# Splitting the last batch of the row sort (scales, bins, ranks, places) into two batches across the vector, tensor and DMA-issuing programs

A Trainium2 kernel in raw Bass, reviewed for correctness before it was run.

## The reference

~~~python
import numpy as np
import jax
import jax.numpy as jnp
def _softmax(x, axis=-1):
    return jax.nn.softmax(x, axis=axis)
def _gelu(x):
    return jax.nn.gelu(x, approximate=True)
def _silu(x):
    return jax.nn.silu(x)
def _sigmoid(x):
    return jax.nn.sigmoid(x)
def _layernorm(x, axis=-1, eps=1e-05):
    m = jnp.mean(x, axis=axis, keepdims=True)
    v = jnp.var(x, axis=axis, keepdims=True)
    return (x - m) / jnp.sqrt(v + eps)
def _scatter_add(tgt, idx, src, axis=0):
    return tgt.at[idx].add(src)
def _segment_sum(src, seg, n):
    return jax.ops.segment_sum(src, seg, n)
kernel_name = 'mk_gnn_ffn_d2_gnn_r8_4d6b20'
def setup_inputs(seed: int=0):
    np.random.seed(seed)
    _w = jnp.asarray
    def _rec_inputs():
        import jax
        import jax.numpy as jnp
        _gk = jax.random.key(seed)
        x = -0.0002117 + 1 * jax.random.normal(jax.random.fold_in(_gk, 1), (1250, 512), jnp.float32)
        _s = jax.random.randint(jax.random.fold_in(_gk, 2), (10000,), 0, 1250, jnp.int32)
        _d = jax.random.randint(jax.random.fold_in(_gk, 3), (10000,), 0, 1250, jnp.int32)
        _loop = jnp.arange(1250, dtype=jnp.int32)
        src = jnp.concatenate([_s, _d, _loop])
        dst = jnp.concatenate([_d, _s, _loop])
        _o = jnp.argsort(dst, stable=True)
        src = src[_o]
        dst = dst[_o]
        return (x, src, dst)
    x, src, dst = _rec_inputs()
    def _L0_gnn_setup():
        import jax, jax.numpy as jnp
        import numpy as np
        N = 6250
        E = 100000
        D = 512
        def _gcn_conv(x, edge_index, W, b):
            n = x.shape[0]
            xw = x @ W.T
            loop = jnp.arange(n, dtype=edge_index.dtype)
            row = jnp.concatenate([edge_index[0], loop])
            col = jnp.concatenate([edge_index[1], loop])
            deg = jax.ops.segment_sum(jnp.ones_like(row, dtype=xw.dtype), col, num_segments=n)
            dinv = jnp.where(deg > 0, jax.lax.rsqrt(deg), 0.0)
            norm = dinv[row] * dinv[col]
            msgs = norm[:, None] * xw[row]
            out = jax.ops.segment_sum(msgs, col, num_segments=n)
            return out + b
        def _batch_norm(h, gamma, beta, eps=1e-05):
            mean = jnp.mean(h, axis=0)
            var = jnp.var(h, axis=0)
            return (h - mean) * jax.lax.rsqrt(var + eps) * gamma + beta
        key = jax.random.key(seed)
        k1, k2, k3, k4, k5, k6 = jax.random.split(key, 6)
        x = jax.random.normal(k1, (N, D), dtype=jnp.float32)
        edge_index = jax.random.randint(k2, (2, E), 0, N, dtype=jnp.int64)
        W = jax.random.normal(k3, (D, D), dtype=jnp.float32) * (1.0 / np.sqrt(D))
        b = jnp.zeros((D,), dtype=jnp.float32)
        gamma = jnp.ones((D,), dtype=jnp.float32)
        beta = jnp.zeros((D,), dtype=jnp.float32)
        return {'x': x, 'edge_index': edge_index, 'W': W, 'b': b, 'gamma': gamma, 'beta': beta}
    _L0_gnn_all = _L0_gnn_setup()
    _L0_gnn_in = {k: v for k, v in _L0_gnn_all.items() if k in ('W', 'b', 'gamma', 'beta')}
    del _L0_gnn_all
    def _L0_ffn_setup():
        import jax, jax.numpy as jnp
        import numpy as np
        from jax import lax
        N_HEADS = 8
        D_KEYS = 128
        HALF = D_KEYS // 2
        N_KEYS = 256
        TOP_K = 8
        D_MODEL = 512
        def _forward(queries, Wq, bq, keys, w_down, w_up):
            N, T, D = queries.shape
            x = queries.reshape(-1, D)
            q = (x @ Wq + bq).reshape(-1, N_HEADS, D_KEYS)
            q1, q2 = (q[..., :HALF], q[..., HALF:])
            s1 = jnp.einsum('bhc,hnc->bhn', q1, keys[:, 0])
            s2 = jnp.einsum('bhc,hnc->bhn', q2, keys[:, 1])
            s1t, i1 = lax.top_k(s1, TOP_K)
            s2t, i2 = lax.top_k(s2, TOP_K)
            all_scores = (s1t[..., :, None] + s2t[..., None, :]).reshape(-1, N_HEADS, TOP_K * TOP_K)
            all_idx = (i1[..., :, None] * N_KEYS + i2[..., None, :]).reshape(-1, N_HEADS, TOP_K * TOP_K)
            scores, best = lax.top_k(all_scores, TOP_K)
            indices = jnp.take_along_axis(all_idx, best, axis=-1)
            w_d = w_down[indices]
            w_u = w_up[indices]
            inner = jnp.einsum('bd,bhkd->bhk', x, w_d)
            vals = jax.nn.relu(inner) * jax.nn.softmax(scores, axis=-1)
            out = jnp.einsum('bhk,bhkd->bd', vals, w_u)
            return out.reshape(N, T, D)
        key = jax.random.key(seed)
        ks = jax.random.split(key, 6)
        N, T = (2, 1024)
        queries = jax.random.normal(ks[0], (N, T, D_MODEL), dtype=jnp.float32)
        Wq = jax.random.normal(ks[1], (D_MODEL, N_HEADS * D_KEYS), dtype=jnp.float32) / np.sqrt(D_MODEL)
        bq = jnp.zeros((N_HEADS * D_KEYS,), dtype=jnp.float32)
        bound = 1.0 / np.sqrt(HALF)
        keys = jax.random.uniform(ks[2], (N_HEADS, 2, N_KEYS, HALF), dtype=jnp.float32, minval=-bound, maxval=bound)
        w_down = jax.random.normal(ks[3], (N_KEYS * N_KEYS, D_MODEL), dtype=jnp.float32) * 0.02
        w_up = jax.random.normal(ks[4], (N_KEYS * N_KEYS, D_MODEL), dtype=jnp.float32) * 0.02
        return {'queries': queries, 'Wq': Wq, 'bq': bq, 'keys': keys, 'w_down': w_down, 'w_up': w_up}
    _L0_ffn_all = _L0_ffn_setup()
    _L0_ffn_in = {k: v for k, v in _L0_ffn_all.items() if k in ('Wq', 'bq', 'keys', 'w_down', 'w_up')}
    del _L0_ffn_all
    def _L1_gnn_setup():
        import jax, jax.numpy as jnp
        import numpy as np
        N_NODES = 6250
        N_EDGES = 100000
        D = 512
        key = jax.random.key(seed)
        k1, k2, k3, k4 = jax.random.split(key, 4)
        x = jax.random.normal(k1, (N_NODES, D), dtype=jnp.float32)
        W = jax.random.normal(k2, (D, D), dtype=jnp.float32) * (1.0 / np.sqrt(D))
        b = jnp.zeros((D,), dtype=jnp.float32)
        src = jax.random.randint(k3, (N_EDGES,), 0, N_NODES, dtype=jnp.int32)
        dst = jax.random.randint(k4, (N_EDGES,), 0, N_NODES, dtype=jnp.int32)
        return {'x': x, 'W': W, 'b': b, 'src': src, 'dst': dst}
    _L1_gnn_all = _L1_gnn_setup()
    _L1_gnn_in = {k: v for k, v in _L1_gnn_all.items() if k in ('W', 'b')}
    del _L1_gnn_all
    def _L1_ffn_setup():
        import jax, jax.numpy as jnp
        import numpy as np
        BINS = jnp.array([-1.5, -1.0, -0.5, 0.0, 0.5, 1.0, 1.5], dtype=jnp.float32)
        N_BINS = BINS.shape[0] + 1
        INDEX = 0
        key = jax.random.key(seed)
        k1, k2 = jax.random.split(key)
        x = jax.random.normal(k1, (8, 512, 512), dtype=jnp.float32)
        W = jax.random.normal(k2, (N_BINS, 512, 512), dtype=jnp.float32) * 0.02
        return {'x': x, 'W': W}
    _L1_ffn_all = _L1_ffn_setup()
    _L1_ffn_in = {k: v for k, v in _L1_ffn_all.items() if k in ('W',)}
    del _L1_ffn_all
    return {'x': x, 'src': src, 'dst': dst, 'L0_gnn_W': _L0_gnn_in['W'], 'L0_gnn_b': _L0_gnn_in['b'], 'L0_gnn_gamma': _L0_gnn_in['gamma'], 'L0_gnn_beta': _L0_gnn_in['beta'], 'L0_ffn_Wq': _L0_ffn_in['Wq'], 'L0_ffn_bq': _L0_ffn_in['bq'], 'L0_ffn_keys': _L0_ffn_in['keys'], 'L0_ffn_w_down': _L0_ffn_in['w_down'], 'L0_ffn_w_up': _L0_ffn_in['w_up'], 'L1_gnn_W': _L1_gnn_in['W'], 'L1_gnn_b': _L1_gnn_in['b'], 'L1_ffn_W': _L1_ffn_in['W']}
def reference(x, src, dst, L0_gnn_W, L0_gnn_b, L0_gnn_gamma, L0_gnn_beta, L0_ffn_Wq, L0_ffn_bq, L0_ffn_keys, L0_ffn_w_down, L0_ffn_w_up, L1_gnn_W, L1_gnn_b, L1_ffn_W):
    import jax
    import jax.numpy as jnp
    def _L0_gnn_ref(x, edge_index, W, b, gamma, beta):
        import jax, jax.numpy as jnp
        import numpy as np
        N = 6250
        E = 100000
        D = 512
        def _gcn_conv(x, edge_index, W, b):
            n = x.shape[0]
            xw = x @ W.T
            loop = jnp.arange(n, dtype=edge_index.dtype)
            row = jnp.concatenate([edge_index[0], loop])
            col = jnp.concatenate([edge_index[1], loop])
            deg = jax.ops.segment_sum(jnp.ones_like(row, dtype=xw.dtype), col, num_segments=n)
            dinv = jnp.where(deg > 0, jax.lax.rsqrt(deg), 0.0)
            norm = dinv[row] * dinv[col]
            msgs = norm[:, None] * xw[row]
            out = jax.ops.segment_sum(msgs, col, num_segments=n)
            return out + b
        def _batch_norm(h, gamma, beta, eps=1e-05):
            mean = jnp.mean(h, axis=0)
            var = jnp.var(h, axis=0)
            return (h - mean) * jax.lax.rsqrt(var + eps) * gamma + beta
        identity = x
        h = _gcn_conv(x, edge_index, W, b)
        h = _batch_norm(h, gamma, beta)
        h = jax.nn.gelu(h, approximate=False)
        return h + identity
    def _L0_ffn_ref(queries, Wq, bq, keys, w_down, w_up):
        import jax, jax.numpy as jnp
        import numpy as np
        from jax import lax
        N_HEADS = 8
        D_KEYS = 128
        HALF = D_KEYS // 2
        N_KEYS = 256
        TOP_K = 8
        D_MODEL = 512
        def _forward(queries, Wq, bq, keys, w_down, w_up):
            N, T, D = queries.shape
            x = queries.reshape(-1, D)
            q = (x @ Wq + bq).reshape(-1, N_HEADS, D_KEYS)
            q1, q2 = (q[..., :HALF], q[..., HALF:])
            s1 = jnp.einsum('bhc,hnc->bhn', q1, keys[:, 0])
            s2 = jnp.einsum('bhc,hnc->bhn', q2, keys[:, 1])
            s1t, i1 = lax.top_k(s1, TOP_K)
            s2t, i2 = lax.top_k(s2, TOP_K)
            all_scores = (s1t[..., :, None] + s2t[..., None, :]).reshape(-1, N_HEADS, TOP_K * TOP_K)
            all_idx = (i1[..., :, None] * N_KEYS + i2[..., None, :]).reshape(-1, N_HEADS, TOP_K * TOP_K)
            scores, best = lax.top_k(all_scores, TOP_K)
            indices = jnp.take_along_axis(all_idx, best, axis=-1)
            w_d = w_down[indices]
            w_u = w_up[indices]
            inner = jnp.einsum('bd,bhkd->bhk', x, w_d)
            vals = jax.nn.relu(inner) * jax.nn.softmax(scores, axis=-1)
            out = jnp.einsum('bhk,bhkd->bd', vals, w_u)
            return out.reshape(N, T, D)
        return _forward(queries, Wq, bq, keys, w_down, w_up)
    def _L1_gnn_ref(x, W, b, src, dst):
        import jax, jax.numpy as jnp
        import numpy as np
        N_NODES = 6250
        N_EDGES = 100000
        D = 512
        N = x.shape[0]
        ones = jnp.ones(src.shape[0], dtype=x.dtype)
        deg_out = jnp.clip(jax.ops.segment_sum(ones, src, num_segments=N), 1.0)
        deg_in = jnp.clip(jax.ops.segment_sum(ones, dst, num_segments=N), 1.0)
        h = x * (deg_out ** (-0.5))[:, None]
        agg = jax.ops.segment_sum(h[src], dst, num_segments=N)
        agg = agg * (deg_in ** (-0.5))[:, None]
        return agg @ W + b
    def _L1_ffn_ref(x, W):
        import jax, jax.numpy as jnp
        import numpy as np
        BINS = jnp.array([-1.5, -1.0, -0.5, 0.0, 0.5, 1.0, 1.5], dtype=jnp.float32)
        N_BINS = BINS.shape[0] + 1
        INDEX = 0
        y = x[..., INDEX]
        mem = jnp.sum(y[..., None] > BINS, axis=-1)
        B, T, D = x.shape
        xf = x.reshape(B * T, D)
        memf = mem.reshape(B * T)
        out = jnp.zeros((B * T, W.shape[-1]), dtype=x.dtype)
        for k in range(N_BINS):
            sel = (memf == k)[:, None].astype(x.dtype)
            out = out + sel * (xf @ W[k])
        return out.reshape(B, T, W.shape[-1])
    edge_index = jnp.stack([src, dst])
    x = x + _L0_gnn_ref(_layernorm(x, axis=-1), edge_index, L0_gnn_W, L0_gnn_b, L0_gnn_gamma, L0_gnn_beta)
    x = x + _L0_ffn_ref(_layernorm(x, axis=-1)[None], L0_ffn_Wq, L0_ffn_bq, L0_ffn_keys, L0_ffn_w_down, L0_ffn_w_up)[0]
    x = x + _L1_gnn_ref(_layernorm(x, axis=-1), L1_gnn_W, L1_gnn_b, src, dst)
    x = x + _L1_ffn_ref(_layernorm(x, axis=-1)[None], L1_ffn_W)[0]
    return x
_drawn_inputs = setup_inputs
def setup_inputs(seed=0):
    import zlib
    import numpy as np
    out = dict(_drawn_inputs(seed))
    spreads = {'L0_gnn_b': (0.0, 0.8),
     'L0_gnn_gamma': (1.0, 0.2),
     'L0_gnn_beta': (0.0, 0.1),
     'L0_ffn_bq': (0.0, 0.8),
     'L1_gnn_b': (0.0, 0.1)}
    factors = {'L0_ffn_Wq': 4.656, 'L0_ffn_keys': 4.636, 'L0_ffn_w_down': 4.707, 'L0_ffn_w_up': 4.154}
    for name, (base, spread) in spreads.items():
        noise = np.random.default_rng([zlib.crc32(name.encode()), seed]).standard_normal(out[name].shape)
        drawn = base * np.exp(spread * noise) if base else spread * noise
        out[name] = jnp.asarray(drawn.astype(out[name].dtype))
    for name, factor in factors.items():
        out[name] = (out[name] * factor).astype(out[name].dtype)
    return out
~~~

## The kernel before

This version passed the check below.

Parts that the change does not touch are left out, as marked.

~~~python
from contextlib import ExitStack
import numpy as np
import concourse.bass as bass
from concourse import mybir
F32 = mybir.dt.float32
F16 = mybir.dt.float16
I32 = mybir.dt.int32
I16 = mybir.dt.int16
U32 = mybir.dt.uint32
ALU = mybir.AluOpType
ACT = mybir.ActivationFunctionType
AX = mybir.AxisListType
P = 128
N = 1250
D = 512
E = 21250
NT = -(-N // P)
NPAD = NT * P
LAST = N - (NT - 1) * P
FT = D // P
H = 8
NK = 256
HK = H * 8
EPS = 1e-5
SPAN = 2 * P
NS = -(-E // SPAN)
TAIL = E - (NS - 1) * SPAN
NO_NODE = 4096
FAR = 1000.0
NOWHERE = 8192.0
EVEN = (NS - 1) // 16 * 16
LAST_EVEN = LAST // 16 * 16
WIN = 32
NW = NPAD // WIN
CODES = NT * WIN
FIXED = 2
KEYS = 2 * (NS + FIXED)
BLOCK = 44
TABLE = 4 * BLOCK
CHUNKS = [(0, 512), (512, 512), (1024, N - 1024)]
SPANS = [(0, 256), (256, 256), (512, 256), (768, 256), (1024, N - 1024)]
PARTS = [(c0, n, o) for c0, n in SPANS for o in range(FT)]
EARLY = (len(SPANS) - 1) * FT
HALVES = {9 + i: (i // 2, i % 2) for i in range(2 * EARLY)}
PART_AFTER = {w: p for w, (p, half) in HALVES.items() if half}
TILES_OF = [2, 4, 6, 8, NT]
ORDER = ["x0", "x1", "x2", "x3", "x4", "w0", "x5", "w1", "x6", "hist", "w2", "degs", "x7", "w3", "x8", "w4", "x9", "w5"]
SUMMED = {"x2": (0, 2), "x3": (2, 4), "w0": (4, 6), "w1": (6, 8), "x6": (8, NT)}
LATE = 8
BATCH = 8
BITS = 7
DEGREES = [(0, 512, 20), (512, 512, 36), (1024, NPAD - 1024, NW)]
FOUR_BANKS = 10
GS = 2
SHARES = 2
COPIED_AHEAD = 2
NG = HK // GS
RING = 10
SPARE = P - LAST
HELD = -(-LAST // SPARE)
WIDTH = -(-HK // (HELD + 1))
OWN = HELD * WIDTH
GUESTS = HK - OWN
NG_LAST = OWN // GS
GROUPS = (NT - 1) * NG + NG_LAST
DB = 4
BINS = 8
ROW = D + 3
ID0 = 2000.0
EARLY_TILES, XR, PER_ROUND = 7, 7, 3
LATE_AT = XR - PER_ROUND
MOST = (NPAD + BINS * (P - 1)) // P
FIRST_ROUND = 1
ROUNDS = FIRST_ROUND + -(-(MOST - EARLY_TILES) // PER_ROUND)
FEWEST = FIRST_ROUND + -(-(NT - EARLY_TILES) // PER_ROUND)
SLOTS = EARLY_TILES + (ROUNDS - FIRST_ROUND) * PER_ROUND
PLACES = BINS * NT + PER_ROUND
BATCHES = [(0, 4), (4, 7), (7, NT)]
SCALES_AFTER = {4: 0, 7: 1}
PLACED_AFTER = {5: 0, 8: 1}
CLEARS = -(-PLACES * ROW // NPAD)
WIDE = [(0, 512), (512, 512), (1024, NPAD - 1024)]
NU = NT
class Places:
    def __init__(self, y_stats, y_inv, y_norm, y_copy, y_keep, queries, q_lag, scores, s_lag, m_lag, sums):
        self.y_stats, self.y_root, self.y_inv, self.y_norm, self.y_flip = y_stats, y_stats, y_inv, y_norm, y_norm
        self.y_copy, self.y_keep = y_copy, y_keep
        self.queries, self.q_copy = queries, [q + q_lag for q in queries]
        self.scores = scores
        self.s_copy = [s + s_lag for s in scores]
        self.maxes = [s + s_lag + m_lag for s in scores]
        self.finds = [s + s_lag + m_lag + 1 for s in scores]
        self.sums, self.best, self.place, self.codes = sums, sums + 1, sums + 2, sums + 3
        self.match, self.rows, self.index, self.exps, self.softmax = sums + 4, sums + 5, sums + 6, sums + 5, sums + 11
STEADY = Places(-36, -32, -32, -28, 2, [8 * c - 28 for c in range(4)], 4, [4 * h - 24 for h in range(H)], 4, 3, 13)
LATER = {2 + 3 * i: 4 + i for i in range(NT - 4)}
W1_MEANS, W1_CENTRED, LATER_ADD = NG + 3, NG + 6, 3
FIRST = Places(-6, -4, -3, -1, 1, [0, 2, 6, 8], 1, [2 * h + 2 for h in range(H)], 1, 1, 19)
FINAL = Places(-36, -32, -32, -28, 2, [8 * c - 28 for c in range(4)], 4, [4 * h - 24 for h in range(H)], 4, 3, 13)
FINAL.codes, FINAL.match, FINAL.rows, FINAL.index = 15, 16, 16, 17
TABLES, ROUTES, ROUTED, HOSTS, LAST_HOST = 1, 4, 7, 12, 28
GATHER, GATHERED, WEIGHT, WEIGHTED = 18, 20, 25, 27
SECOND = Places(-28, -23, -21, -18, 2, [-16, -12, -8, -4], 4, [2 * h - 8 for h in range(H)], 3, 2, 14)
def at_search(i, g):
    return [(i + a, FINAL if i + a == NT - 1 else (None, FIRST, SECOND, STEADY)[min(i + a, 3)], g - NG * (a - 1)) for a in (1, 2, 3) if i + a < NT and (a < 3 or i + a > 2)]
def groups_of(i):
    return NG if i < NT - 1 else NG_LAST
class AfterTile:
    def __init__(self, i):
        self.add, self.flip, self.stats, self.root, self.copy, self.inv = (9, 10, 10, 11, 12, 14) if i < NT - 1 else (8, 9, 9, 10, 11, 12)
        self.times = [14, 15, 16, 17] if i < NT - 1 else [12, 12, 13, 13]
        self.keep = 20 if i < NT - 1 else 14
UNIT_TILES = [(0, 1), (2, 3), (4, 5), (6, 7), (8, 9)]
PAIRED = 4
TWO_BANKS = (PAIRED - 1) * NU + 4
UNIT_MM, UNIT_ADD, WIDEN = {}, {}, {}
for p_ in range(PAIRED):
    step_, add_ = (5, 6) if p_ < PAIRED - 1 else (3, 4)
    for u_ in range(NU):
        m_ = (2 * p_ + 2) * NG + 22 + step_ * u_
        UNIT_MM[m_], UNIT_ADD[m_ + add_] = p_ * NU + u_, p_ * NU + u_
        if u_ % 4 == 0:
            WIDEN[m_ - 3] = 3 * p_ + u_ // 4
SCALED = {(2 * PAIRED) * NG + 28 + 3 * u_: u_ for u_ in range(NU)}
BEGUN = {(NT - 1) * NG + 23 + u_: u_ for u_ in range(3)}
for q_ in range(3):
    WIDEN[(NT - 1) * NG + (15, 19, 21)[q_]] = 3 * PAIRED + q_
LAST_WIDE = 3 * (PAIRED + 1)
def widened(k, q, s, n):
    if q == LAST_WIDE - 1:
        return k.qT[:, s * 256:s * 256 + n]
    at = q % 2 * 1024 + s * 512
    return k.wide[:, at:at + n]
def units_through(q):
    return q // 3 * NU + (4, 8, NU)[q % 3]
def part_of(m):
    return (m + 2) % 3
class Net:
    pass
def lay_out(nc, ctx, k):
    def sb(name, cols, dt=F32, rows=P):
        return ctx.enter_context(nc.sbuf_tensor(name, [rows, cols], dt))
    k.AT = sb("AT", NT * NPAD)
    k.x = sb("x", NT * D)
    k.big = sb("big", 16 * 1024)
# ... lines 146 to 211 left out
    k.zxv = k.AT[:, 0:NT * ROW].rearrange("p (t c) -> p t c", c=ROW)
    k.upper = k.y[:, 0:P]
    k.ones1 = k.y[:, P:2 * P]
    k.xb = [k.x[:, r * ROW:(r + 1) * ROW] for r in range(XR)]
    k.ob = [k.outT[:, r * D:(r + 1) * D] for r in range(XR)]
# ... lines 217 to 242 left out
    k.comb = sb("comb", NT)
    k.bst = sb("bst", FT * len(SPANS) * 6)
    k.bmv = sb("bmv", 2 * FT)
    k.bsd = sb("bsd", FT)
# ... lines 247 to 274 left out
    k.mem = piece(80, NT)
    k.sel = piece(96, NT * BINS)
    k.rank = piece(176, NT * BINS)
    k.cnt = [piece(256 + n * BINS, BINS) for n in range(len(BATCHES) - 1)]
    k.cmp = piece(344, BINS * NT)
    k.tiles = piece(424, BINS)
# ... lines 281 to 300 left out
    def ps(name, cols, dt=F32):
        return ctx.enter_context(nc.psum_tensor(name, [P, cols], dt))
# ... lines 303 to 308 left out
    k.ZB = banks[0:3]
    k.RK = banks[4:6]
    k.Q = banks[1]
    k.S = k.acc[1][:, 0:1024].rearrange("p (c n) -> p c n", c=2)
# ... lines 313 to 326 left out
def program(nc, x_d, xt_d, src_d, dst_d, w0t_d, par_d, wq_d, keys_d, wdu_d, w1_d, b1_d, we_d, out_d):
    k = Net()
    with ExitStack() as ctx:
        k.nc = nc
        lay_out(nc, ctx, k)
        def sem(name):
            return ctx.enter_context(nc.semaphore(name))
# ... lines 334 to 341 left out
        k.x_in = sem("x_in")
        k.xt_in = [sem(f"xt_in{c}") for c in range(len(CHUNKS))]
        k.w_in = sem("w_in")
        k.par_in = sem("par_in")
# ... lines 346 to 386 left out
        k.agg_ready = sem("agg_ready")
        k.scaled = sem("scaled")
        k.bnvar_ready = sem("bnvar_ready")
        k.bnsd_ready = sem("bnsd_ready")
# ... lines 391 to 453 left out
        k.rank_psum = sem("rank_psum")
        k.pos_ready = sem("pos_ready")
        k.sorted = sem("sorted")
        k.counted = sem("counted")
# ... lines 458 to 462 left out
        k.landed = [ctx.enter_context(nc.semaphore(f"landed{r}")) for r in range(RING)]
        k.x_d, k.xt_d, k.src_d, k.dst_d, k.w0t_d, k.par_d, k.wq_d = x_d, xt_d, src_d, dst_d, w0t_d, par_d, wq_d
        k.zs_d = nc.dram_tensor("sorted_rows", (PLACES * P, ROW), F32).ap()
# ... lines 466 to 543 left out
def pool_program(pool, k):
# ... lines 545 to 587 left out
    for t in range(NT):
        if t < NT - 1:
            pool.wait_ge(k.at_free, t + 1)
        else:
            pool.wait_ge(k.agg_ready, len(PARTS))
        if t == COPIED_AHEAD:
            pool.wait_ge(k.bn_ready, 2)
# ... lines 595 to 633 left out
    pool.wait_ge(k.x2_done, NT)
    pool.memset(k.upper, 0.0)
    pool.memset(k.ones1, 1.0)
    pool.iota(k.iotasi, pattern=[[1, SLOTS]], base=0, channel_multiplier=0)
    pool.iota(k.ids, pattern=[[P, NT]], base=0, channel_multiplier=1)
    pool.drain()
    pool.affine_select(out=k.upper, in_=k.upper, compare_op=ALU.is_ge, fill=1.0, base=0,
                       pattern=[[-1, P]], channel_multiplier=1)
    pool.tensor_copy(k.iotas, k.iotasi)
# ... lines 643 to 648 left out
    pool.drain().then_inc(k.ids_ready, 1)
    for n, (a, b) in enumerate(BATCHES):
        pool.wait_ge(k.pos_ready, n + 1)
        for t in range(a, b):
            pool.indirect_dma_start(out=k.zs_d, out_offset=bass.IndirectOffsetOnAxis(ap=k.posi[:, t:t + 1], axis=0),
                                    in_=k.zx[t], in_offset=None).then_inc(k.sorted, 16)
    def store(m, r):
        pool.wait_ge(k.x4_done, m + 1)
        pool.sem_inc(k.x4_seen, 1)
        pool.indirect_dma_start(out=k.out_d, out_offset=bass.IndirectOffsetOnAxis(ap=k.oid[r], axis=0),
                                in_=k.ob[r], in_offset=None, bounds_check=N - 1,
                                oob_is_err=False).then_inc(k.stored[r], 16)
    for m in range(EARLY_TILES):
        store(m, m)
# ... lines 663 to 683 left out
def act_program(act, k):
# ... lines 685 to 687 left out
    act.activation(k.iotaX, k.iotai[:, 0:P].unsqueeze(2).to_broadcast([P, P, BLOCK]), copy).then_inc(k.iota_ready, 1)
    def codes_of(table, bank):
        return act.activation(table[:, 0:2 * NS].rearrange("p (q b) -> p b q", b=2),
                              bank[:, 0:2 * NS].rearrange("p (b q) -> p b q", b=2), copy).then_inc(k.edgeT_done, 1)
    act.wait_ge(k.edgeT_ready, 1)
    codes_of(k.src16, k.banks[4])
# ... lines 694 to 920 left out
    def row_squares(t):
# ... lines 922 to 927 left out
        act.activation(k.squares[t % 2], k.zx[t][:, 0:D], ACT.Square, bias=less_mean,
                       accum_out=k.mv[:, NT + t:NT + t + 1]).then_inc(k.var4_ready, 1)
    for a, b in BATCHES:
        for t in range(a, b):
            row_squares(t)
# ... lines 933 to 953 left out
def dve_program(dve, k):
# ... lines 955 to 1074 left out
    def scaled_part(p):
# ... lines 1076 to 1079 left out
        dve.tensor_tensor(k.outT[:, o * NPAD + c0:o * NPAD + c0 + n], k.banks[2 + p % 4][:, 0:n], k.dinvB[:, c0:c0 + n],
                          ALU.mult).then_inc(k.scaled, 1)
    def part_stats(p):
        c0, n, o = PARTS[p]
        c = p // FT
        dve.drain()
        dve.bn_stats(k.bst[:, (o * len(SPANS) + c) * 6:(o * len(SPANS) + c + 1) * 6], k.outT[:, o * NPAD + c0:o * NPAD + c0 + n])
    def residual(t):
        tile = k.x[:, t * D:(t + 1) * D]
# ... lines 1089 to 1135 left out
    def row_stats(o):
        scaled_part(EARLY + o)
        part_stats(EARLY + o)
        dve.drain()
        dve.bn_aggr(bmv[:, o, :], k.bst[:, o * 6 * len(SPANS):(o + 1) * 6 * len(SPANS)]).then_inc(k.bnvar_ready, 1)
    def row_scales(o):
        rows, shifts = slice(o, o + 2), slice(FT + o, FT + o + 2)
# ... lines 1143 to 1158 left out
    dve.wait_ge(k.loops_done, NT)
    out_degrees(len(DEGREES) - 1, 0, NT)
    dve.drain().then_inc(k.sums_done, 1)
    dve.tensor_tensor(k.degout[:, 0:NT], k.degout[:, 0:NT], k.degout[:, NT:2 * NT], ALU.add)
# ... lines 1163 to 1207 left out
    def add_unit(n):
        piece = k.agg1[:, n % NU * D:(n % NU + 1) * D]
        bank = k.G[n % 2 if n >= TWO_BANKS else 0]
        dve.wait_ge(k.g_ready, n + 1)
        if n < NU:
            dve.tensor_copy(piece, bank).then_inc(k.g_used, 1)
        else:
            dve.tensor_tensor(piece, piece, bank, ALU.add).then_inc(k.g_used, 1)
    def maxes(i, h):
        dve.wait_ge(k.sc_ready, i * H + h + 1)
# ... lines 1218 to 1392 left out
        dve.tensor_copy(k.posf[:, places], k.posab[:, places])
        dve.drain()
        marked = k.pickh[:, 8 * 2 * at:8 * 2 * (at + n)]
        dve.tensor_tensor(marked.rearrange("p (j a) -> p j a", a=8),
                          k.posf[:, places].unsqueeze(2).to_broadcast([P, 2 * n, 8]),
                          k.iota8h[:, :].unsqueeze(1).to_broadcast([P, 2 * n, 8]), ALU.is_equal)
        dve.drain()
        marked4 = marked.rearrange("p (h j a) -> p h j a", h=2 * hh, a=8)
        dve.tensor_tensor(marked4, marked4, rows_of.rearrange("p (h a) -> p h a", a=8).unsqueeze(2)
                          .to_broadcast([P, 2 * hh, 8, 8]), ALU.mult)
        dve.drain()
        dve.tensor_reduce(k.iab[:, places], marked.rearrange("p (j a) -> p j a", a=8), AX.X, ALU.add)
        dve.drain()
        dve.scalar_tensor_tensor(k.idx[0][:, heads], k.iab[:, 2 * at:2 * at + n], float(NK),
                                 k.iab[:, 2 * at + n:2 * (at + n)], ALU.mult, ALU.add).then_inc(k.idx_ready, 1)
    y_stats(0)
    y_inv(0)
    for i in range(1, 4):
        add_gelu(i)
    for b in range(SHARES):
        first_pair(4 * b)
        first_pair(4 * b + 2)
        first_part(b)
    sums_of = k.best[:, :].rearrange("p (h a) -> p h a", a=8)
    dve.tensor_tensor(k.sm[:, :].rearrange("p (h a) -> p h a", a=8), sums_of,
                      sums_of[:, :, 0:1].to_broadcast([P, H, 8]), ALU.subtract).then_inc(k.exp_in, 1)
    dve.sem_inc(k.sc_ready, H // 2)
    softmax(0)
    dve.wait_ge(k.degosq_ready, 1)
    dve.reciprocal(k.dri[:, 2 * NT:3 * NT], k.dsq[:, 2 * NT:3 * NT])
    dve.drain()
    for g in range(FIRST.y_stats, 0):
        search_step(1, FIRST, g)
    for i in range(NT):
        tile(i)
    lt8 = k.lt8.rearrange("p (a b) -> p a b", a=BINS)
    dve.tensor_tensor(lt8, k.iota8[:, :].unsqueeze(1).to_broadcast([P, BINS, BINS]),
                      k.iota8[:, :].unsqueeze(2).to_broadcast([P, BINS, BINS]), ALU.is_lt)
    x_add(NT - 1)
    x_stats(NT - 1)
    x_inv(NT - 1)
    dve.drain()
    def row_scales(n):
        a, b = BATCHES[n]
        dve.wait_ge(k.sd4_ready, n + 1)
        inv = k.zxv[:, a:b, D:D + 1]
        less_mean = k.mv[:, a:b].unsqueeze(2)
        dve.reciprocal(inv, k.rs[:, a:b].unsqueeze(2))
        dve.tensor_tensor(k.z0[:, a:b].unsqueeze(2), k.zxv[:, a:b, 0:1], less_mean, ALU.add)
        dve.drain()
        dve.tensor_tensor(k.z0[:, a:b].unsqueeze(2), k.z0[:, a:b].unsqueeze(2), inv, ALU.mult)
        dve.tensor_tensor(k.zxv[:, a:b, D + 1:D + 2], less_mean, inv, ALU.mult)
        dve.drain()
    def binned(a, b, firsts):
        gtb = k.gtb.rearrange("p (t b) -> p t b", t=NT)[:, a:b, :]
        dve.tensor_tensor(gtb, k.bins[:, :].unsqueeze(1).to_broadcast([P, b - a, BINS - 1]),
                          firsts.to_broadcast([P, b - a, BINS - 1]), ALU.is_lt)
        dve.drain()
        dve.tensor_reduce(k.mem[:, a:b], gtb, AX.X, ALU.add)
        dve.drain()
        dve.tensor_tensor(k.sel.rearrange("p (t b) -> p t b", t=NT)[:, a:b, :],
                          k.iota8[:, :].unsqueeze(1).to_broadcast([P, b - a, BINS]),
                          k.mem[:, a:b].unsqueeze(2).to_broadcast([P, b - a, BINS]), ALU.is_equal).then_inc(k.sel_ready, 1)
    def placed(n):
        a, b = BATCHES[n]
        rank = k.rank[:, a * BINS:b * BINS]
        dve.wait_ge(k.rank_psum, n + 1)
        dve.tensor_tensor(rank, k.RK[0][:, a * BINS:b * BINS], k.sel[:, a * BINS:b * BINS], ALU.mult)
        dve.drain()
        dve.tensor_reduce(k.posn[:, a:b], rank.rearrange("p (t b) -> p t b", b=BINS), AX.X, ALU.add)
        dve.drain()
        if n == 0:
            dve.wait_ge(k.ids_ready, 1)
        dve.scalar_tensor_tensor(k.posi[:, a:b], k.mem[:, a:b], float(NT * P), k.posn[:, a:b], ALU.mult, ALU.add)
        dve.drain().then_inc(k.pos_ready, 1)
    def scaled(n):
        a, b = BATCHES[n]
        row_scales(n)
        binned(a, b, k.z0[:, a:b].unsqueeze(2))
        if b < NT:
            dve.drain()
            dve.tensor_reduce(k.cnt[n], k.sel[:, 0:b * BINS].rearrange("p (t b) -> p b t", b=BINS), AX.X,
                              ALU.add).then_inc(k.counted, 1)
    for t in range(NT):
        if t == NT - 1:
            dve.wait_ge(k.wide_ready, LAST_WIDE)
        dve.wait_ge(k.g1_ready, t + 1)
        dve.wait_ge(k.xb_ready, t + 1)
        dve.scalar_tensor_tensor(k.zx[t][:, 0:D], k.F[t % 6], k.dri[:, NT + t:NT + t + 1],
                                 k.x[:, t * D:(t + 1) * D], ALU.mult, ALU.add,
                                 accum_out=k.rsum[:, t:t + 1]).then_inc(k.x3_done, 1)
        if t in SCALES_AFTER:
            scaled(SCALES_AFTER[t])
        if t in PLACED_AFTER:
            placed(PLACED_AFTER[t])
    scaled(len(BATCHES) - 1)
    placed(len(BATCHES) - 1)
    dve.wait_ge(k.e_consts, 1)
    dve.wait_ge(k.rank_psum, len(BATCHES) + 1)
    cmp_ = k.cmp.rearrange("p (b m) -> p b m", b=BINS)
    dve.tensor_tensor(cmp_, k.RK[1][:, 0:BINS].unsqueeze(2).to_broadcast([P, BINS, NT]),
                      k.thr[:, :].unsqueeze(1).to_broadcast([P, BINS, NT]), ALU.is_gt)
    dve.drain()
    dve.tensor_reduce(k.tiles, cmp_, AX.X, ALU.add)
    dve.drain()
    dve.tensor_tensor(lt8, lt8, k.tiles.unsqueeze(1).to_broadcast([P, BINS, BINS]), ALU.mult)
    dve.drain()
    dve.tensor_reduce(k.base, lt8, AX.X, ALU.add)
    dve.drain()
    cmps = k.cmps.rearrange("p (m b) -> p m b", m=SLOTS)
    dve.tensor_tensor(cmps, k.base.unsqueeze(1).to_broadcast([P, SLOTS, BINS]),
                      k.iotas.unsqueeze(2).to_broadcast([P, SLOTS, BINS]), ALU.is_le)
    dve.drain()
    dve.tensor_reduce(k.binf, cmps, AX.X, ALU.add)
    dve.drain()
    dve.tensor_tensor(cmps, cmps, k.base.unsqueeze(1).to_broadcast([P, SLOTS, BINS]), ALU.mult)
    dve.tensor_scalar(k.bini, k.binf, -1.0, None, ALU.add)
    dve.scalar_tensor_tensor(k.at, k.binf, float(NT), k.iotas, ALU.mult, ALU.add)
    dve.drain()
    dve.tensor_reduce(k.begins, cmps, AX.X, ALU.max)
    dve.drain()
    dve.scalar_tensor_tensor(k.ati, k.at, -float(NT), k.begins, ALU.add, ALU.subtract)
    dve.drain().then_inc(k.places_ready, 1)
    dve.tensor_tensor(k.used, k.base[:, BINS - 1:BINS], k.tiles[:, BINS - 1:BINS], ALU.add)
    dve.drain()
    dve.tensor_scalar(k.less, k.used, -float(EARLY_TILES + PER_ROUND), None, ALU.add)
    dve.drain()
    dve.tensor_scalar(k.begun, k.iota8[:, 0:ROUNDS - FEWEST], float(PER_ROUND), k.less, ALU.mult, ALU.is_lt)
    dve.drain()
    dve.tensor_reduce(k.fullf, k.begun, AX.X, ALU.add)
    dve.drain()
    dve.tensor_scalar(k.rounds, k.fullf, float(FEWEST), None, ALU.add)
    dve.drain().then_inc(k.rounds_ready, 1)
    def finish(m, part, r, stored):
        if stored is not None:
            dve.wait_ge(k.stored[r], stored)
        dve.wait_ge(k.e_ready, m + 1)
        dve.tensor_scalar(k.oid[r], k.xb[r][:, D + 2:ROW], -1.0, ID0, ALU.mult, ALU.add)
        dve.tensor_tensor(k.ob[r], k.xb[r][:, 0:D], k.E[part], ALU.add)
        dve.drain().then_inc(k.x4_done, 1)
    for m in range(2):
        dve.wait_ge(k.loaded[m], 16)
        dve.tensor_scalar(k.zn[part_of(m)], k.xb[m][:, 0:D], k.xb[m][:, D:D + 1], k.xb[m][:, D + 1:D + 2], ALU.mult,
                          ALU.add).then_inc(k.zn_ready, 1)
    rounds = dve.value_load(k.rounds[0:1, 0:1], min_val=FEWEST, max_val=ROUNDS)
    for m in range(EARLY_TILES):
        finish(m, part_of(m), m, None)
    with dve.Fori(FIRST_ROUND, rounds) as q:
        for i in range(PER_ROUND):
            finish(q * PER_ROUND + (LATE_AT + i), i, LATE_AT + i, q * 16)
def pe_program(pe, k):
    ident = k.ident[:, :]
    pe.wait_ge(k.consts, 1)
    def flip_codes(bank, codes):
        for b in range(2):
            ins = pe.transpose(bank[:, b * NS:(b + 1) * NS], codes[:, b * P:(b + 1) * P],
                               k.ident[0:NS, 0:NS])
        return ins
    pe.wait_ge(k.codes_ready, 1)
    flip_codes(k.banks[4], k.emf[:, SPAN:2 * SPAN])
    flip_codes(k.tr[1], k.emf[:, 0:SPAN]).then_inc(k.edgeT_ready, 1)
    pe.matmul(k.banks[3], k.ident[0:NS, :], k.emf[:, 0:D], start=True, stop=True)
    def weight_sums(rows):
        for f in rows:
# ... lines 1557 to 1602 left out
    def window(w, first, words, later):
# ... lines 1604 to 1612 left out
        for c in range(2):
            chunk(w, base, c, k.fixed[w % 3][c], c == 0, False)
        if (w + 2) % BATCH == 0 and w + 2 < NW:
            later = words_of(pe, k, w + 2)
        with pe.Fori(first, end) as row:
# ... lines 1618 to 1620 left out
            for c in range(2):
                ins = chunk(w, col, 2 * FIXED + c, k.looped[:, c * CODES:][:, bass.ds(half, CODES)], False, False)
            ins.then_inc(k.looped_used, 1)
        pe.wait_ge(k.fixed_ready, FIXED * w + FIXED)
        for c in range(2):
            ins = chunk(w, base, 2 + c, k.fixed[w % 3][2 + c], False, c == 1)
        ins.then_inc(k.acc_ready, 1)
        return end, later if (w + 1) % BATCH == 0 else words, later
# ... lines 1629 to 1633 left out
    def part(p, tiles):
        c0, n, o = PARTS[p]
        if tiles[0] == 0:
# ... lines 1637 to 1640 left out
            if p >= 4:
                pe.wait_ge(k.scaled, p - 3)
        for t in tiles:
            ins = pe.matmul(k.banks[2 + p % 4][:, 0:n], k.xw[:, t * D + o * P:t * D + (o + 1) * P],
                            k.AT[:, t * NPAD + c0:t * NPAD + c0 + n], start=(t == 0), stop=(t == NT - 1))
            if p == len(PARTS) - 1 and t < NT - 1:
                ins.then_inc(k.at_free, 1)
        if tiles[-1] == NT - 1:
# ... lines 1649 to 1675 left out
    for w in range(NW, 9 + 2 * EARLY):
        p, half = HALVES[w]
        part(p, range(half * NT // 2, (half + 1) * NT // 2))
    for p in range(EARLY, len(PARTS)):
        part(p, range(NT))
    def flip_gelu(i, bank, rows):
        for o in rows:
            ins = pe.transpose(bank[:, o * P:(o + 1) * P], k.outT[:, o * NPAD + i * P:o * NPAD + (i + 1) * P], ident)
        return ins
    def unread(bank, rows, times):
        for _ in range(times):
            pe.matmul(bank, ident, rows, start=True, stop=True)
    pe.wait_ge(k.wq_in, 16)
    pe.wait_ge(k.keys_in, 16)
    unread(k.YT, k.wq[:, 0:D], 2)
    pe.wait_ge(k.gelu_done, 2)
    for i in range(4):
        flip_gelu(i, k.early[i], range(2))
    unread(k.YT, k.wq[:, 0:D], 1)
    for i in range(4):
        pe.wait_ge(k.gelu_done, 6 if i else 4)
# ... lines 1697 to 1732 left out
    def times_w1(i, f):
# ... lines 1734 to 1738 left out
        if f == FT - 1:
            ins.then_inc(k.g_psum, 1)
    def add_up(bank, j, t, begin, end):
        p = j // 2
        pe.wait_ge(k.wide_ready, 3 * p + t // 4 + 1)
        counts = widened(k, 3 * p + t // 4, j % 2, WIDE[t // 4][1])
        return pe.matmul(bank, counts[:, t % 4 * P:(t % 4 + 1) * P], k.g[j % 3], start=begin, stop=end)
    def unit(n):
        pe.wait_ge(k.g_kept, UNIT_TILES[n // NU][-1] + 1)
# ... lines 1748 to 1751 left out
        if n == TWO_BANKS:
            pe.wait_ge(k.inner_ready, (NT - 1) * NG)
        bank = k.G[n % 2 if n >= TWO_BANKS else 0]
        add_up(bank, 2 * (n // NU), n % NU, True, False)
        add_up(bank, 2 * (n // NU) + 1, n % NU, False, True).then_inc(k.g_ready, 1)
    def begin_rows(t):
        pe.wait_ge(k.g_used, PAIRED * NU)
        pe.wait_ge(k.g_kept, NT - 1)
        if t >= 6:
            pe.wait_ge(k.x3_done, t - 5)
        add_up(k.F[t % 6], NT - 2, t, True, False)
    def route():
        pe.wait_ge(k.tables_ready, 1)
# ... lines 1765 to 1774 left out
    def host_rows():
        rows = k.iab[:, 0:HK]
        pe.wait_ge(k.rows_known, 1)
        pe.wait_ge(k.routes_ready, 1)
        pe.matmul(k.gather_psum, k.takes, rows[:, 0:OWN], start=True, stop=False)
        for h in range(HELD):
            ins = pe.matmul(k.gather_psum[:, h * WIDTH:(h + 1) * WIDTH], k.hosts[:, h, :], rows[:, HK - WIDTH:HK],
                            start=False, stop=(h == HELD - 1))
        ins.then_inc(k.rows_psum, 1)
    def host_weights():
        weights = k.prob[:, (NT - 1) % 2 * HK:((NT - 1) % 2 + 1) * HK]
        pe.wait_ge(k.weights_known, 1)
        pe.matmul(k.weight_psum, k.takes, weights[:, 0:OWN], start=True, stop=False)
        for h in range(HELD):
            ins = pe.matmul(k.weight_psum[:, (h + 1) * WIDTH - GUESTS:(h + 1) * WIDTH], k.hosts[:, h, :], weights[:, OWN:HK],
                            start=False, stop=(h == HELD - 1))
        ins.then_inc(k.weights_psum, 1)
    def last_step(g):
# ... lines 1793 to 1807 left out
            queries(i, at.queries.index(g))
        if g in at.scores:
            scores(i, at.scores.index(g))
    def tile(i):
        for g in range(groups_of(i)):
            for j, at, place in at_search(i, g):
                search_step(j, at, place)
            n = i * NG + g
            if n == W1_MEANS:
                w1_means()
            if n in LATER:
                if n == 2:
                    pe.wait_ge(k.gelu_done, 8)
                pe.wait_ge(k.x1_done, LATER[n])
                flip_gelu(LATER[n], k.TK[1], range(FT)).then_inc(k.tk_ready, 1)
            if i == 1 and g == 0:
                pe.wait_ge(k.x1_done, NT)
            if i and g == AfterTile(i).flip:
                flip_x2(i - 1)
            if i:
                for f in range(FT):
                    if AfterTile(i).times[f] == g:
                        times_w1(i - 1, f)
            if i >= 2 and g == 0:
                pe.wait_ge(k.g_kept, i - 1)
            if i == NT - 2:
                last_step(g)
            if n in UNIT_MM:
                unit(UNIT_MM[n])
            if n in BEGUN:
                begin_rows(BEGUN[n])
            pe.wait_ge(k.diag_ready, n + 1)
            for s in range(GS):
                row = k.slot[(n % RING) * GS + s][:, D:2 * D]
                c = ((n % DB) * GS + s) * P
                ins = pe.matmul(k.O[i % 2], k.diag[:, c:c + P], row,
                                start=(g == 0 and s == 0), stop=(g == groups_of(i) - 1 and s == GS - 1))
            ins.then_inc(k.grp_done, 1)
    pe.sem_inc(k.grp_done, RING)
    def first_scores(h):
        pe.wait_ge(k.qT_done, h + 1)
        if h == 1:
            pe.wait_ge(k.x1_done, 4)
        elif h % 2:
            pe.wait_ge(k.topk_done, h - 1)
        elif h:
            pe.wait_ge(k.sc_ready, h // 2)
        for c in range(2):
            half = slice(64 * c, 64 * c + 64)
            ins = pe.matmul(k.S1[c] if h % 2 else k.S[:, c, 0:NK], k.qT[half, (h % 4) * P:(h % 4 + 1) * P],
                            k.keys[half, h * NK:(h + 1) * NK], start=True, stop=True)
        ins.then_inc(k.s_ready, 1)
    unread(k.YT, k.wq[:, 0:D], 2)
    flip_y(0)
    for c in range(4):
        queries(0, c)
        first_scores(2 * c)
        first_scores(2 * c + 1)
    for g in range(FIRST.y_flip, 0):
        search_step(1, FIRST, g)
    for i in range(NT):
        tile(i)
    flip_x2(NT - 1)
    for f in range(FT):
        times_w1(NT - 1, f)
    def ranks(n):
        a, b = BATCHES[n]
        if n:
            pe.wait_ge(k.pos_ready, n)
            pe.wait_ge(k.counted, n)
            pe.matmul(k.RK[0][:, a * BINS:b * BINS].rearrange("p (t b) -> p t b", b=BINS), k.ones1,
                      k.cnt[n - 1].unsqueeze(1).to_broadcast([P, b - a, BINS]), start=True, stop=False)
        else:
            pe.wait_ge(k.e_consts, 1)
        pe.wait_ge(k.sel_ready, n + 1)
        pe.matmul(k.RK[0][:, a * BINS:b * BINS], k.upper, k.sel[:, a * BINS:b * BINS], start=(n == 0), stop=False)
        for t in range(a, b - 1):
            ins = pe.matmul(k.RK[0][:, (t + 1) * BINS:b * BINS].rearrange("p (t b) -> p t b", b=BINS), k.ones1,
                            k.sel[:, t * BINS:(t + 1) * BINS].unsqueeze(1).to_broadcast([P, b - 1 - t, BINS]),
                            start=False, stop=(t == b - 2))
        ins.then_inc(k.rank_psum, 1)
    def totals():
        pe.matmul(k.RK[1][:, 0:BINS], k.ones1, k.cnt[-1], start=True, stop=False)
        for t in range(*BATCHES[-1]):
            ins = pe.matmul(k.RK[1][:, 0:BINS], k.ones1, k.sel[:, t * BINS:(t + 1) * BINS], start=False, stop=(t == NT - 1))
        ins.then_inc(k.rank_psum, 1)
    for t in range(NT):
        if t >= len(BEGUN):
            begin_rows(t)
        if t == 6:
            ranks(0)
        if t == NT - 1:
            ranks(1)
        if t == 0:
            pe.wait_ge(k.g_kept, NT)
        add_up(k.F[t % 6], NT - 1, t, False, True).then_inc(k.g1_ready, 1)
    pe.wait_ge(k.x3_done, 6)
    unread(k.F[5], k.g[(NT - 1) % 3], 2)
    ranks(2)
    totals()
    unread(k.F[5], k.g[(NT - 1) % 3], 8)
    pe.wait_ge(k.we_in, 16 * BINS)
    def flip_z(m, part):
        pe.wait_ge(k.zn_ready, m + 1)
        for f in range(FT):
            ins = pe.transpose(k.ZB[part][:, f * P:(f + 1) * P], k.zn[part][:, f * P:(f + 1) * P], ident)
        ins.then_inc(k.zt_ready, 1)
    def times_expert(part, b, f):
        return pe.matmul(k.E[part], k.zT[part][:, f * P:(f + 1) * P],
                         k.big[:, bass.ds(b * (FT * D) + f * D, D)], start=(f == 0), stop=(f == FT - 1))
    def expert(m, part, freed, then):
        at = k.bini[0:1, m:m + 1] if isinstance(m, int) else k.bini[0:1, bass.ds(m, 1)]
        b = pe.value_load(at, min_val=0, max_val=BINS - 1)
        pe.wait_ge(k.zT_done, m + 1)
        if freed is not None:
            pe.wait_ge(k.x4_done, freed)
        times_expert(part, b, 0)
        times_expert(part, b, 1)
        if then is not None:
            flip_z(*then)
        times_expert(part, b, 2)
        times_expert(part, b, 3).then_inc(k.e_ready, 1)
    pe.wait_ge(k.places_ready, 1)
    flip_z(0, part_of(0))
    unread(k.F[5], k.g[(NT - 1) % 3], 1)
    for m in range(EARLY_TILES - 1):
        expert(m, part_of(m), m - 2 if m >= 3 else None, (m + 1, part_of(m + 1)))
    pe.wait_ge(k.rounds_ready, 1)
    rounds = pe.value_load(k.rounds[0:1, 0:1], min_val=FEWEST, max_val=ROUNDS)
    with pe.Fori(FIRST_ROUND, rounds) as q:
        for i in range(PER_ROUND):
            m = q * PER_ROUND + (LATE_AT + i)
            expert(q * PER_ROUND + (3 + i), (i + 2) % 3, q * PER_ROUND + (1 + i), (m, i))
    expert(pe.snap(rounds * PER_ROUND + 3), 2, pe.snap(rounds * PER_ROUND + 1), None)
def kernel(**inputs):
    import concourse.bacc as _bacc
    from concourse.bass_utils import run_bass_kernel_spmd as _run
    a = {n: np.asarray(v) for n, v in inputs.items()}
    def cols(v):
        return v.reshape(-1, P).T
    arrays = {
        "in_x": a["x"], "in_xt": a["x"].T, "in_src": a["src"], "in_dst": a["dst"],
        "in_w0t": a["L0_gnn_W"].T,
        "in_par": np.concatenate([cols(a["L0_gnn_b"]), cols(a["L0_gnn_gamma"]), cols(a["L0_gnn_beta"]),
                                  cols(a["L0_gnn_beta"]), cols(a["L0_ffn_bq"])], axis=1),
        "in_wq": a["L0_ffn_Wq"],
        "in_keys": a["L0_ffn_keys"].transpose(1, 3, 0, 2).reshape(P, H * NK),
        "in_wdu": np.concatenate([a["L0_ffn_w_down"], a["L0_ffn_w_up"]], axis=1),
        "in_w1": a["L1_gnn_W"], "in_b1": a["L1_gnn_b"], "in_we": a["L1_ffn_W"],
    }
    arrays = {n: np.ascontiguousarray(v) for n, v in arrays.items()}
    nc = _bacc.Bacc("TRN2", target_bir_lowering=False, num_devices=1, dynamic_dma_scratch_size=8192)
    args = [nc.dram_tensor(n, v.shape, mybir.dt.from_np(v.dtype), kind="ExternalInput").ap()
            for n, v in arrays.items()]
    args.append(nc.dram_tensor("out", (N, D), F32, kind="ExternalOutput").ap())
    program(nc, *args)
    r = _run(nc, [arrays], core_ids=[0])
    return r.results[0]["out"]
~~~

## The change

The last batch of tiles in the bin sort, tiles 7 to 9, becomes two batches, (7, 9) and (9, 10). Scales, bins and ranks of tiles 7 and 8 can then proceed while tile 9 is still being normalised, and their rows can be scattered earlier. Ranks of the last tile go to the second rank bank, `k.RK[1]`, so that they need not wait until the vector engine has read the third batch's ranks out of `k.RK[0]`. One filler matmul between the two rank groups keeps the tensor engine busy.

~~~diff
--- before.py
+++ after.py
@@ -74,9 +74,9 @@
 ROUNDS = FIRST_ROUND + -(-(MOST - EARLY_TILES) // PER_ROUND)
 FEWEST = FIRST_ROUND + -(-(NT - EARLY_TILES) // PER_ROUND)
 SLOTS = EARLY_TILES + (ROUNDS - FIRST_ROUND) * PER_ROUND
 PLACES = BINS * NT + PER_ROUND
-BATCHES = [(0, 4), (4, 7), (7, NT)]
+BATCHES = [(0, 4), (4, 7), (7, NT - 1), (NT - 1, NT)]
 SCALES_AFTER = {4: 0, 7: 1}
 PLACED_AFTER = {5: 0, 8: 1}
 CLEARS = -(-PLACES * ROW // NPAD)
 WIDE = [(0, 512), (512, 512), (1024, NPAD - 1024)]
@@ -1456,9 +1456,9 @@
     def placed(n):
         a, b = BATCHES[n]
         rank = k.rank[:, a * BINS:b * BINS]
         dve.wait_ge(k.rank_psum, n + 1)
-        dve.tensor_tensor(rank, k.RK[0][:, a * BINS:b * BINS], k.sel[:, a * BINS:b * BINS], ALU.mult)
+        dve.tensor_tensor(rank, k.RK[n // 3][:, a * BINS:b * BINS], k.sel[:, a * BINS:b * BINS], ALU.mult)
         dve.drain()
         dve.tensor_reduce(k.posn[:, a:b], rank.rearrange("p (t b) -> p t b", b=BINS), AX.X, ALU.add)
         dve.drain()
         if n == 0:
@@ -1484,10 +1484,12 @@
         if t in SCALES_AFTER:
             scaled(SCALES_AFTER[t])
         if t in PLACED_AFTER:
             placed(PLACED_AFTER[t])
-    scaled(len(BATCHES) - 1)
-    placed(len(BATCHES) - 1)
+    scaled(2)
+    scaled(3)
+    placed(2)
+    placed(3)
     dve.wait_ge(k.e_consts, 1)
     dve.wait_ge(k.rank_psum, len(BATCHES) + 1)
     cmp_ = k.cmp.rearrange("p (b m) -> p b m", b=BINS)
     dve.tensor_tensor(cmp_, k.RK[1][:, 0:BINS].unsqueeze(2).to_broadcast([P, BINS, NT]),
@@ -1871,19 +1873,22 @@
     for f in range(FT):
         times_w1(NT - 1, f)
     def ranks(n):
         a, b = BATCHES[n]
+        bank = k.RK[n // 3]
         if n:
-            pe.wait_ge(k.pos_ready, n)
+            if n < 3:
+                pe.wait_ge(k.pos_ready, n)
             pe.wait_ge(k.counted, n)
-            pe.matmul(k.RK[0][:, a * BINS:b * BINS].rearrange("p (t b) -> p t b", b=BINS), k.ones1,
+            pe.matmul(bank[:, a * BINS:b * BINS].rearrange("p (t b) -> p t b", b=BINS), k.ones1,
                       k.cnt[n - 1].unsqueeze(1).to_broadcast([P, b - a, BINS]), start=True, stop=False)
         else:
             pe.wait_ge(k.e_consts, 1)
         pe.wait_ge(k.sel_ready, n + 1)
-        pe.matmul(k.RK[0][:, a * BINS:b * BINS], k.upper, k.sel[:, a * BINS:b * BINS], start=(n == 0), stop=False)
+        ins = pe.matmul(bank[:, a * BINS:b * BINS], k.upper, k.sel[:, a * BINS:b * BINS], start=(n == 0),
+                        stop=(b == a + 1))
         for t in range(a, b - 1):
-            ins = pe.matmul(k.RK[0][:, (t + 1) * BINS:b * BINS].rearrange("p (t b) -> p t b", b=BINS), k.ones1,
+            ins = pe.matmul(bank[:, (t + 1) * BINS:b * BINS].rearrange("p (t b) -> p t b", b=BINS), k.ones1,
                             k.sel[:, t * BINS:(t + 1) * BINS].unsqueeze(1).to_broadcast([P, b - 1 - t, BINS]),
                             start=False, stop=(t == b - 2))
         ins.then_inc(k.rank_psum, 1)
     def totals():
@@ -1903,8 +1908,10 @@
         add_up(k.F[t % 6], NT - 1, t, False, True).then_inc(k.g1_ready, 1)
     pe.wait_ge(k.x3_done, 6)
     unread(k.F[5], k.g[(NT - 1) % 3], 2)
     ranks(2)
+    unread(k.F[5], k.g[(NT - 1) % 3], 1)
+    ranks(3)
     totals()
     unread(k.F[5], k.g[(NT - 1) % 3], 8)
     pe.wait_ge(k.we_in, 16 * BINS)
     def flip_z(m, part):
~~~

## The check

The check is the build for the chip, then a run in the instruction-level simulator with its race detector on. The run must end, and the outputs must be finite and agree with the reference within bounds. The ways it can end:

A. it passes
B. a data race: two accesses to the same memory (SBUF, PSUM or DRAM) that nothing orders, a PSUM bank conflict among them
C. a semaphore race: a wait that different increments can meet, or an increment or clear that is not ordered with a wait and can change what the wait sees
D. deadlock or hang: instructions wait on each other for ever, whether the build finds the cycle, the simulator stops, or the run times out
E. NaN or inf turns up in an output or on the way
F. wrong values: finite, but they differ from the reference by more than the check allows
G. a read of memory that was never written or still holds another tile's data, or an access out of bounds
H. the build refuses the kernel: no space, an operand or instruction that the hardware rules do not allow, or a check of the builder such as low-precision accumulation
I. the chip stops the program with an error

## The review, before the run

With NT = 10, the batches are (0,4), (4,7), (7,9), (9,10). The engines touched are PE (`ranks`, `totals`), DVE (`scaled`, `placed`), Pool (scatter) and ACT (squares and the scales behind `sd4_ready`).

**PSUM bank `k.RK[1]`: least trust.**
- It now has two uses. `ranks(3)` writes columns 72:80, because `bank = k.RK[n // 3]`. `totals()` writes columns 0:8 of the same bank.
- The last matmul of `ranks(3)` raises `rank_psum` to 4. PE then goes straight into `totals()`, whose first matmul has no wait in front of it.
- On DVE, `placed(3)` waits only for `rank_psum` 4 (`dve.wait_ge(k.rank_psum, n + 1)`). It then reads `k.RK[n // 3][:, a * BINS:b * BINS]`, which is `RK[1][:, 72:80]`.
- The increment to 5 comes after `totals()` and is awaited only after `placed(3)`. Nothing therefore orders the two `totals()` matmuls with that read.
- The columns are disjoint, so the values would survive: `start=True` clears written bits, not data. The bank and all quadrants are the same, however. The Trainium skill's page "PSUM — Partial Sum Buffer" counts a TensorE write beside a VectorE read in one bank and quadrant as a collision, even at disjoint columns.
- The old version had no such pair. `placed(2)` read `RK[0]` while `totals()` wrote `RK[1]`. `ranks(1)` and `ranks(2)` waited on `pos_ready` although their columns were disjoint from those being read.
- The overlap is also likely in time. PE has a filler matmul between `ranks(2)` and `ranks(3)`. DVE has only a few tiny operations in `scaled(3)` and `placed(2)`, so it can already be waiting when `rank_psum` reaches 4. Its read would then start beside `totals()`.

**Bank `k.RK[0]`.** `ranks(2)` still waits for `pos_ready` 2, so `placed(1)` has finished reading. `ranks(3)` leaves this bank alone while `placed(2)` reads it. Safe.

**Accumulation flags.**
- `ranks(2)`: start on the count matmul, then `upper`, then one loop trip at t = 7 that stops.
- `ranks(3)`: start on the count matmul, then `upper` with `stop=(b == a + 1)` true. The loop is empty and `ins` is defined by the new assignment.
- `totals()` opens its group after `ranks(3)` has closed. Safe.

**Semaphore counts.**
- `sel_ready` gets 4 increments and is awaited up to 4.
- `counted` gets 3, from batches with b < NT, and `ranks(3)` awaits 3.
- `rank_psum` gets 4 + 1, and `len(BATCHES) + 1` is 5.
- `pos_ready` gets 4, and Pool awaits n + 1 up to 4.
- `sd4_ready` needs 4. The ACT loop runs over `BATCHES`, though the increment itself is in omitted lines.

**Deadlock.** DVE runs `scaled(2)`, `scaled(3)`, `placed(2)`, `placed(3)`. `ranks(3)` needs only `counted` 3 and `sel_ready` 4, both raised before `placed(2)`. `placed(2)` needs `ranks(2)`, which precedes `ranks(3)` on PE. No cycle.

**Values.** `cnt[2]` sums `sel` over tiles 0 to 8. `ranks(3)` adds it to the within-tile prefix. `totals()` starts from `cnt[-1]` and adds only tile 9. Both agree with the old sums.

**SBUF.**
- `k.cnt` grows from 16 to 24 columns, ending at 280. The visible pieces leave 272:344 free before `k.cmp`, but omitted layout lines could use 272:280. This is a smaller doubt.
- DVE reads of `sel` in `placed(2)` and `placed(3)` come after drains.
- Pool's scatter of tiles 7 and 8 reads `posi[:, 7:9]` while `placed(3)` writes only `posi[:, 9:10]`.

**Possible escape.** If the race detector compares only byte ranges in PSUM, the disjoint columns pass.

A 0.20, B 0.69, C 0.02, D 0.02, E 0.01, F 0.03, G 0.01, H 0.01, I 0.01.

Forecast: B.

## The result

The version failed with a data race.

~~~text
PsumBankConflict: PSUM bank conflict (core 0): DVE READ(acc1) and the earlier PE WRITE(acc1) both use PSUM bank 5, partitions 0-31, and nothing orders them: the earlier instruction is PE instruction #1973 and engine DVE is only synchronized with PE instructions through #1971. Two engines may not access one 2048-byte PSUM bank within the same 32-partition quadrant at the same time, reads included and whether or not their bytes overlap (here partitions 0-127 on PE and 0-127 on DVE): the bank is one single-ported RAM per partition and the hardware does not arbitrate. On trn2 the NEFF runs to completion and NRT reports TRAINIUM_NC_ERROR_TYPE_PSUM_COLLISION (NRT_EXEC_COMPLETED_WITH_ERR, code 1004), a colliding read can return corrupted data and a colliding Activation or DVE write is mostly dropped; measured for every pairing of a PE write, an Activation read or write and a DVE read or write in one block, clean across quadrants and across banks. Order the two with a semaphore wait, or put them on different banks. (neuron-cc's scheduler fences such pairs, in a pass concourse does not run; Tile serializes the accesses to each PSUM bank.)
Prior Instruction I-18328 :  PE Matmult out=[dt.float32@acc1_set+1024:[[1536, 128], [1, 8]]] in=[dt.float32@back_set+1704:[[2560, 128], [1, 8]], dt.float32@front_set+6272:[[11264, 128], [1, 128]]] start_tensor_calc=False stop_tensor_calc=True tile_size=(128, 128) tile_position=(0, 0)  update:S[rank_psum]++1
Current Instruction I-11594 : DVE TensorTensor wait:S[rank_psum]>=4 out=[dt.float32@back_set+1784:[[2560, 128], [1, 8]]] in=[dt.float32@acc1_set+1096:[[1536, 128], [1, 8]], dt.float32@back_set+1704:[[2560, 128], [1, 8]]] op=AluOpType.mult 
~~~

## The repair

A later version passed the same check. Against the failing version:

~~~diff
--- before.py
+++ after.py
@@ -1451,19 +1451,19 @@
         dve.tensor_reduce(k.mem[:, a:b], gtb, AX.X, ALU.add)
         dve.drain()
         dve.tensor_tensor(k.sel.rearrange("p (t b) -> p t b", t=NT)[:, a:b, :],
                           k.iota8[:, :].unsqueeze(1).to_broadcast([P, b - a, BINS]),
                           k.mem[:, a:b].unsqueeze(2).to_broadcast([P, b - a, BINS]), ALU.is_equal).then_inc(k.sel_ready, 1)
     def placed(n):
         a, b = BATCHES[n]
         rank = k.rank[:, a * BINS:b * BINS]
         dve.wait_ge(k.rank_psum, n + 1)
-        dve.tensor_tensor(rank, k.RK[n // 3][:, a * BINS:b * BINS], k.sel[:, a * BINS:b * BINS], ALU.mult)
+        dve.tensor_tensor(rank, (k.F[4] if n == 3 else k.RK[0])[:, a * BINS:b * BINS], k.sel[:, a * BINS:b * BINS], ALU.mult)
         dve.drain()
         dve.tensor_reduce(k.posn[:, a:b], rank.rearrange("p (t b) -> p t b", b=BINS), AX.X, ALU.add)
         dve.drain()
         if n == 0:
             dve.wait_ge(k.ids_ready, 1)
         dve.scalar_tensor_tensor(k.posi[:, a:b], k.mem[:, a:b], float(NT * P), k.posn[:, a:b], ALU.mult, ALU.add)
         dve.drain().then_inc(k.pos_ready, 1)
     def scaled(n):
         a, b = BATCHES[n]
@@ -1868,19 +1868,19 @@
     for g in range(FIRST.y_flip, 0):
         search_step(1, FIRST, g)
     for i in range(NT):
         tile(i)
     flip_x2(NT - 1)
     for f in range(FT):
         times_w1(NT - 1, f)
     def ranks(n):
         a, b = BATCHES[n]
-        bank = k.RK[n // 3]
+        bank = k.F[4] if n == 3 else k.RK[0]
         if n:
             if n < 3:
                 pe.wait_ge(k.pos_ready, n)
             pe.wait_ge(k.counted, n)
             pe.matmul(bank[:, a * BINS:b * BINS].rearrange("p (t b) -> p t b", b=BINS), k.ones1,
                       k.cnt[n - 1].unsqueeze(1).to_broadcast([P, b - a, BINS]), start=True, stop=False)
         else:
             pe.wait_ge(k.e_consts, 1)
         pe.wait_ge(k.sel_ready, n + 1)
~~~

## Which parts matter

Each of these was run through the same check:

- only the part of the repair at lines 1460 to 1460 (from `dve.tensor_tensor(rank, k.RK[n // 3][:, a * BINS:b * BINS], k.sel[:, a`) of the failing version: failed with a data race ("RaceCondition: Single-core race (core 0) / WRITE(sorted_rows) without proper synchronization with prior op WRITE(sorted_rows) that updates sorted to 16, but this WRITE only waited on sorted >= 0. Both are SDMA packets (numbered per (queue, engine) ring, over the whole run, in the order their producers registered them): prior is packet #628 on SWDGE queue 0 (qPoolDynamic) engine 1; current is packet #637 on SWDGE queue 0 (qPoolDynamic) engine 1: same ring (engine 1), but no packet from #628 up to (not including) #637 carries DMB or WB, and a bit on the la")
- only the part of the repair at lines 1877 to 1877 (from `bank = k.RK[n // 3]`) of the failing version: failed with a data race, as before

## Why

**The fault.** Two lines of the change place the last batch's ranks in the bank that `totals()` uses for the bin totals. PE writes them through `bank = k.RK[n // 3]`, and DVE reads them through `dve.tensor_tensor(rank, k.RK[n // 3][:, a * BINS:b * BINS], k.sel[:, a * BINS:b * BINS], ALU.mult)`. For n = 3 both pick `k.RK[1]`. `totals()` writes `k.RK[1][:, 0:BINS]`.

**The two instructions.** NT is 10, so batch 3 is (9, 10) and its columns are 72:80.
- The DVE instruction reads `acc1_set+1096`, which is 1024 + 72. It waits on `rank_psum` 4. This is the multiply in `placed(3)`.
- The PE instruction writes eight columns at `acc1_set+1024`, with start false and stop true, and increments `rank_psum`. This is the last matmul of `totals()`. Its operand at `back_set+1704` is the same eight `sel` columns that the DVE instruction reads.

**The missing order.** In PE order, `ranks(3)` issues a count matmul and an `upper` matmul. The loop `range(9, 9)` is empty, so the `upper` matmul carries the fourth increment of `rank_psum`. `totals()` follows with no wait in front of it. It issues one opening matmul and one loop trip, since `range(*BATCHES[-1])` is `range(9, 10)`.

That is two matmuls after the increment, which fits "only synchronized with PE instructions through #1971" beside the write at #1973. The fifth increment comes from that last matmul, and DVE waits for it only after `placed(3)`. PE waits for nothing that `placed(3)` raises. The columns 0:8 and 72:80 do not overlap, but the rule goes by bank and quadrant.

The version before had no such pair. Its last `placed` read `RK[0]` while `totals()` wrote `RK[1]`.

**The repair.** It moves only the ranks of batch 3, to `k.F[4]`, on both engines. `totals()` stays alone in `RK[1]`, where DVE reads it after `rank_psum` 5. This cures the fault, because the read and the later matmuls no longer share a bank.

`F[4]` is free at that point. Among tiles 0 to 9 only tile 4 has t % 6 = 4, and `pe.wait_ge(k.x3_done, 6)` stands before `ranks(2)`, so DVE has consumed it. The fillers write `F[5]`. The layout of `F` is among the lines left out, so that `F[4]` collides with nothing else rests on the passing run.

**Both lines are needed.**
- With only the line at 1877, PE writes `F[4]` but DVE still reads `RK[1]` beside `totals()`. It failed with a data race, as before.
- With only the line at 1460, DVE reads `F[4]` while PE writes the ranks to `RK[1]`. DVE multiplies leftover contents of `F[4]` (tile 4's, by the lines shown) by `sel`. That run failed with a race between two scatter writes to `sorted_rows`. Bad places that coincide with other rows' places would explain it, but the message does not print the places.

**Not involved.** The new batch list, the order of the `scaled` and `placed` calls, the guard `if n < 3`, the `stop=(b == a + 1)` flag and the extra filler matmul are unchanged in the passing version.

Another way out would be `pe.wait_ge(k.pos_ready, 4)` at the head of `totals()`. The code shows no cycle in it, because `placed(3)` needs only `rank_psum` 4, but it would hold PE back (not run).

## On a chip

It can do harm on a chip: the Trainium skill's "PSUM — Partial Sum Buffer" page says that a TensorE write beside a VectorE read in one bank and quadrant raises a collision (status 1004) even at disjoint columns, and that colliding readers mostly get wrong data (fewer elements for smaller footprints), which here could misplace rows in the sort. That happens only if the two accesses coincide in time. Nothing shown measures this kernel on a chip, so how often they would meet is open.

## The review in hindsight

The review was right. The deciding step was to ask what stands between the fourth increment of `rank_psum` and the next PE write: "PE then goes straight into `totals()`, whose first matmul has no wait in front of it." Together with treating disjoint columns of one bank as a conflict, that gives the tool's pair exactly.

One supporting claim was weak. The review said DVE "can already be waiting when `rank_psum` reaches 4", so that the overlap was likely. The `upper` matmul of `ranks(3)` waits for `sel_ready` 4, which DVE raises at the end of `scaled(3)`. DVE then still has all of `placed(2)` to run, with three operations and three drains. After that signal PE, if it is already waiting there, needs only the `upper` matmul and the two of `totals()`.

DVE may therefore well arrive after `totals()`, and the tool does call the PE write the earlier one. The verdict did not need the overlap, because missing order alone is enough for the checker.

## What to carry to other kernels

When a result is moved to another PSUM bank to gain overlap, list every other reader and writer of that bank on the other engines and check the order against each, even where the columns are disjoint. A semaphore raised by one matmul orders a reader only with that matmul and those before it; a later matmul into the same bank and quadrant must be ordered with that reader too, or go to another bank. Change the writer and the reader of a moved buffer together: here each half of the repair alone failed, one with a race, as before, and the other with a race in the scatter to `sorted_rows`.
